# A change to a kernel

A Trainium2 kernel in raw Bass. Each change is traced through the code before it is run; then its result is given, and at the end why.

## The inputs

The reference program's inputs, by name, type and shape:

~~~text
L0_attn_x: float32 [1, 2048, 512]
L0_attn_w_qkv: float32 [1536, 512]
L0_attn_b_qkv: float32 [1536]
L0_attn_w_out: float32 [512, 512]
L0_attn_b_out: float32 [512]
L0_ffn_gate_W_packed: int32 [4096, 256]
L0_ffn_gate_scales: float32 [4096, 16]
L0_ffn_up_W_packed: int32 [4096, 256]
L0_ffn_up_scales: float32 [4096, 16]
L0_ffn_down_W_packed: int32 [512, 2048]
L0_ffn_down_scales: float32 [512, 128]
~~~

## The kernel

This version passes the check below. Parts that the changes do not touch are left out, as marked.

~~~python
from contextlib import ExitStack
import concourse.bass as bass
from concourse import mybir
ALU = mybir.AluOpType
ACT = mybir.ActivationFunctionType
AX = mybir.AxisListType
F32 = mybir.dt.float32
F32R = mybir.dt.float32r
F16 = mybir.dt.float16
BF16 = mybir.dt.bfloat16
I32 = mybir.dt.int32
P = 128
TOKENS = 2048
D = 512
KT = D // P
TB = 512
# ... lines 17 to 22 left out
GATE, UP, DOWN = 0, 1, 2
FP4_BLOCK = 32
SCALE_ROWS = 8
# ... lines 26 to 33 stand in the diff
GELU_A = 0.044715
GELU_C = 0.7978845608028654
FFN_BACK = CODE * CODE * CODE * 0.25
# ... lines 37 to 39 left out
def cols(i, n):
    return slice(i * n, (i + 1) * n)
def split_products(pe, out, w_high, w_low, x_high, x_low, first, last):
    pe.matmul(out, w_high, x_high, start=first, stop=False, skip_group_check=True)
    pe.matmul(out, w_high, x_low, start=False, stop=False, skip_group_check=True)
    return pe.matmul(out, w_low, x_high, start=False, stop=last, skip_group_check=True)
QUARTERS = TB // P
def quarter(j):
    return slice(j * HD, (j + 1) * HD)
class NormConstants:
    def __init__(self, nc, ctx):
        self.averager = ctx.enter_context(nc.sbuf_tensor("averager", [P, HD], F32))
        self.eps = ctx.enter_context(nc.sbuf_tensor("eps", [P, 1], F32))
        self.spreaders = ctx.enter_context(nc.sbuf_tensor("spreaders", [P, QUARTERS, P], F32))
        self.mean = ctx.enter_context(nc.sbuf_tensor("mean", [P, P], F32))
        self.std = ctx.enter_context(nc.sbuf_tensor("std", [P, P], F32))
        self.ready = ctx.enter_context(nc.semaphore("constants_ready"))
    def fill(self, dve):
# ... lines 58 to 61 left out
        for j in range(QUARTERS):
            dve.memset(self.spreaders[j * HD:j * HD + 1, j, :], 1.0).then_inc(self.ready, 1)
    def wait(self, engine):
        engine.wait_ge(self.ready, 3 + QUARTERS)
class Norm:
    def __init__(self, nc, ctx, tag, x, x_high, x_low, centred, squares, constants, mean_bank, var_bank, x_loaded):
        def sem(name):
            return ctx.enter_context(nc.semaphore(f"{tag}_{name}"))
# ... lines 70 to 87 left out
    def quarter_sums(self, pe, bank, tile, k):
        for j in range(QUARTERS):
            last = pe.matmul(bank[quarter(j), 0:P], self.averager[:], tile[:, cols(j, P)],
                             start=(k == 0), stop=(k == KT - 1), skip_group_check=True)
        return last
    def spread(self, pe, bank, quarters):
        for j in range(QUARTERS):
            last = pe.matmul(bank[:, cols(j, P)], self.spreaders[:, j, :], quarters[:], start=True, stop=True,
                             skip_group_check=True)
        return last
    def sums(self, pe, tb):
# ... lines 99 to 102 left out
        for k in range(KT):
            last = self.quarter_sums(pe, self.mean_bank[tb % 2], self.x[:, k, cols(tb, TB)], k)
        last.then_inc(self.sums_ready, 1)
    def take_mean(self, act, tb):
# ... lines 107 to 109 left out
        act.activation(self.mean[:], self.mean_bank[tb % 2][:, 0:P], ACT.Copy).then_inc(self.mean_taken, 1)
    def spread_mean(self, pe, tb):
        pe.wait_ge(self.mean_taken, tb + 1)
        self.spread(pe, self.mean_bank[tb % 2], self.mean).then_inc(self.mean_ready, 1)
# ... lines 114 to 127 left out
    def variance(self, pe, tb):
        if tb >= 2:
            pe.wait_ge(self.normed_ready, KT * (tb - 1))
        for k in range(KT):
            pe.wait_ge(self.squares_ready, KT * tb + k + 1)
            last = self.quarter_sums(pe, self.var_bank[tb % 2], self.squares[:, k, :], k)
        last.then_inc(self.variance_ready, 1)
# ... lines 135 to 140 left out
    def invert(self, dve, tb):
        dve.wait_ge(self.std_ready, tb + 1)
        dve.reciprocal(self.std[:], self.std[:]).then_inc(self.rstd_ready, 1)
    def spread_inverse(self, pe, tb):
        pe.wait_ge(self.rstd_ready, tb + 1)
        self.spread(pe, self.var_bank[tb % 2], self.std).then_inc(self.spread_ready, 1)
    def scale(self, dve, tb):
        dve.wait_ge(self.spread_ready, tb + 1)
        for k in range(KT):
            tile = self.centred[tb % 2][:, k, :]
            dve.tensor_tensor(tile, tile, self.var_bank[tb % 2], ALU.mult).then_inc(self.normed_ready, 1)
# ... lines 152 to 156 left out
    def low(self, pool, tb):
        for k in range(KT):
            pool.wait_ge(self.high_ready, KT * tb + k + 1)
            pool.tensor_tensor(self.x_low[:, k, cols(tb, TB)], self.centred[tb % 2][:, k, :],
                               f32(self.x_high[:, k, cols(tb, TB)]), ALU.subtract).then_inc(self.low_ready, 1)
def ffn(nc, tag, x, bank, constants, packed, scales, x_in, x_out):
    with ExitStack() as ctx:
        def sb(name, shape, dtype):
            return ctx.enter_context(nc.sbuf_tensor(f"{tag}_{name}", shape, dtype))
        def sem(name):
            return ctx.enter_context(nc.semaphore(f"{tag}_{name}"))
# ... lines 168 to 173 left out
        with ExitStack() as overlaid:
            def norm_sb(name, shape):
                return overlaid.enter_context(nc.sbuf_tensor(f"{tag}_{name}", shape, F32))
# ... lines 177 to 209 left out
        block = ctx.enter_context(nc.Block())
        @block.sync
        def _(sp):
# ... lines 213 to 217 left out
            if x_in is not None:
                sp.dma_start(x[:, :, cols(0, TB)], x_in[:, :, cols(0, TB)]).then_inc(x_loaded[0], 16)
            for piece in range(NPIECE):
                load_words(0, piece)
            if x_in is not None:
                for tb in range(1, NTB):
                    sp.dma_start(x[:, :, cols(tb, TB)], x_in[:, :, cols(tb, TB)]).then_inc(x_loaded[tb], 16)
# ... lines 225 to 228 left out
            if x_out is not None:
                for tb in range(NTB):
                    for k in range(KT):
                        st = NTB * (NGROUP - 1) + tb
                        sp.wait_ge(down_free, KT * st + KT + k + 1)
                        sp.dma_start(x_out[:, k, cols(tb, TB)], x[:, k, cols(tb, TB)]).then_inc(stored, 16)
                sp.wait_ge(stored, 16 * NTB * KT)
        @block.tensor
        def _(pe):
            def gate_up_part(gg, s, tb, m, piece, first=False, norm=False):
# ... lines 239 to 243 left out
                for k in range(KT):
# ... lines 245 to 248 left out
                    last = split_products(
# ... lines 250 to 252 left out
                if piece == UP:
                    last.then_inc(gate_up_ready, 1)
# ... lines 255 to 260 left out
            def down(gg, s, tb):
# ... lines 262 to 264 left out
                for k in range(KT):
                    pe.wait_ge(down_free, 32 * gg + (16 * s + 4 * tb + k + 1))
                    for m in range(2):
                        last = split_products(
# ... lines 269 to 271 left out
                    last.then_inc(down_ready, 1)
# ... lines 273 to 321 left out
        def _(dve):
            def unpack(gg, s, piece, first=False):
# ... lines 324 to 342 left out
                dve.tensor_tensor(weight[:, q % 2, :, :], halves,
                                  word_scales[:, piece, :].unsqueeze(1).broadcast_to([P, 2, PIECE]),
                                  ALU.mult).then_inc(weight_ready, 1)
# ... lines 346 to 361 left out
            def add_down(gg, s, tb):
                for k in range(KT):
                    dve.wait_ge(down_ready, 32 * gg + (16 * s + 4 * tb + k + 1))
                    dve.scalar_tensor_tensor(out=x[:, k, cols(tb, TB)], in0=down_bank[k],
                                             scalar=FFN_BACK, in1=x[:, k, cols(tb, TB)],
                                             op0=ALU.mult, op1=ALU.add).then_inc(down_free, 1)
# ... lines 368 to 419 left out
        def _(act):
# ... lines 421 to 425 left out
            def gelu_tiles(gg, s, tb, tiles=range(2), after_down=None):
                for m in tiles:
# ... lines 428 to 436 left out
                    act.activation(inner[:, tb % 2, m, 0, :], product[m], ACT.Copy).then_inc(inner_high_ready, 1)
# ... lines 438 to 478 left out
            with act.Fori(1, NGROUP // 2 - 1) as gg:
# ... lines 480 to 483 left out
        @block.gpsimd
        def _(pool):
# ... lines 486 to 490 left out
            def gelu_tiles(gg, s, tb, tiles=range(2)):
                for m in tiles:
# ... lines 493 to 520 left out
            group(0, 1, False)
            with pool.Fori(1, NGROUP // 2 - 1) as gg:
                group(gg, 0, False)
# ... lines 524 to 556 stand in the diff
         for item in [("chunk", t)] + ([("rows", ROWS_AT[t])] if t in ROWS_AT else [])]
# ... lines 558 to 563 stand in the diff
        return ITEMS_BEFORE.index(item)
    return len(ITEMS_BEFORE) + len(ITEMS) * during + ITEMS.index(item)
def item_at(place):
# ... lines 567 to 572 left out
class Heads:
    STACK = 3 * HD
    ROWS = STACK + 2
    LOAD = 7 * 16
    def __init__(self, nc, ctx, max_bank, qk_parts, v_parts):
        def sb(name, shape, dtype):
            return ctx.enter_context(nc.sbuf_tensor(name, shape, dtype))
        def sem(name):
            return ctx.enter_context(nc.semaphore(name))
        self.queries, self.keys, self.values = [], [], []
        with ExitStack() as overlaid:
            self.norm_centred = overlaid.enter_context(nc.sbuf_tensor("qkv_centred", [P, 2, KT, TB], F32))
        self.add_slot(nc, ctx)
        self.max_bank, self.qk_parts, self.v_parts = max_bank, qk_parts, v_parts
# ... lines 587 to 592 stand in the diff
        self.key_mask = sb("key_mask", [P, P], F32)
        self.query_mask = sb("query_mask", [P, TB], F32)
        self.masked = sb("masked", [P, 2, TB], F32)
        self.token = sb("token", [P, len(DIAGONAL)], F32)
        self.key_mask_b = sb("key_mask_b", [P, P], BF16)
        with ExitStack() as overlaid:
            self.wv = overlaid.enter_context(nc.sbuf_tensor("wv", [P, KT, D], F32))
# ... lines 600 to 605 stand in the diff
        self.max_scores_ready = sem("max_scores_ready")
        self.max_taken = sem("max_taken")
        self.max_steps = sem("max_steps")
        self.max_parts_ready = sem("max_parts_ready")
        self.rows_in_bank = sem("rows_in_bank")
        self.rows_ready = sem("rows_ready")
    def add_slot(self, nc, ctx):
# ... lines 613 to 622 stand in the diff
                         self.qk_parts[part, bass.ds(h * HD, HD), :]).then_inc(self.loaded[i], 16)
# ... lines 624 to 630 stand in the diff
        if before < 0:
            return
        (kind, j), s = item_at(before)
        if kind == "chunk":
            pe.wait_ge(self.max_taken, 120 * hp + (SLOTS * s + j + 1))
        else:
            pe.wait_ge(self.rows_ready, 12 * hp + (NTB * s + RANK[j] + 1))
    def max_chunk(self, pe, hp, s, m):
# ... lines 639 to 643 left out
        width = TB if c < b else (qt % 4 + 1) * P
        out = self.max_bank[max_bank_of(s, ("chunk", m))]
        last = pe.matmul(out[:, 0:width], self.queries[i][0:self.STACK, cols(qt, P)],
                         self.keys[i][0:self.STACK, c * TB:c * TB + width], start=True, stop=True,
                         skip_group_check=True)
        last.then_inc(self.max_scores_ready, 1)
    def rows(self, pe, hp, s, b, alone=False):
        pe.wait_ge(self.max_parts_ready, 12 * hp + (4 * s + RANK[b] + 1))
        if not alone:
            self.wait_for_max_bank(pe, hp, s, ("rows", b))
        for j in range(4):
            last = pe.matmul(self.max_bank[max_bank_of(s, ("rows", b))][0:2, cols(j, P)],
                             self.max_parts[:, b % 2, j, :], self.ident_r[:],
                             start=True, stop=True, skip_group_check=True)
        last.then_inc(self.rows_in_bank, 1)
    def take_max(self, dve, hp, s, m):
        b, qt, c = CHUNKS[m]
        dve.wait_ge(self.max_scores_ready, 120 * hp + (SLOTS * s + m + 1))
        width = TB if c < b else (qt % 4 + 1) * P
        scores = self.max_bank[max_bank_of(s, ("chunk", m))][:, 0:width]
# ... lines 664 to 666 left out
        else:
            d = DIAGONAL.index(m)
            if d >= 2:
                dve.wait_ge(self.max_taken, 120 * hp + (SLOTS * s + DIAGONAL[d - 2] + 1))
            elif s >= 1:
                dve.wait_ge(self.max_taken, 120 * hp + (SLOTS * (s - 1) + DIAGONAL[d - 2] + 1))
            dve.memset(self.token[:, d:d + 1], 0.0)
            dve.tensor_tensor_reduce(out=self.masked[:, d % 2, 0:width], in0=scores, in1=self.query_mask[:, TB - width:TB],
                                     scale=1.0, scalar=MASKED, op0=ALU.add, op1=ALU.max,
                                     accum_out=chunk_max).then_inc(self.max_taken, 1)
    def split_max(self, dve, hp, s, b):
        n = 4 * s + RANK[b]
        dve.wait_ge(self.max_taken, 120 * hp + (SLOTS * s + LAST_CHUNK[b] + 1))
# ... lines 680 to 688 left out
    def store_rows(self, act, hp, s, b):
        act.wait_ge(self.rows_in_bank, 12 * hp + (4 * s + RANK[b] + 1))
        act.activation(self.queries[s % 3][self.STACK:self.ROWS, cols(b, TB)],
                       self.max_bank[max_bank_of(s, ("rows", b))][0:2, :], ACT.Copy).then_inc(self.rows_ready, 1)
# ... lines 693 to 701 left out
def project_in(nc, x, bank, constants, w_v, b_v, w_qk, b_qk, qk_parts, v_parts, heads):
    with ExitStack() as ctx:
        def sb(name, shape, dtype):
            return ctx.enter_context(nc.sbuf_tensor(name, shape, dtype))
        def sem(name):
            return ctx.enter_context(nc.semaphore(name))
        ITEM_BANKS = 4
# ... lines 709 to 736 left out
        block = ctx.enter_context(nc.Block())
        @block.sync
        def _(sp):
# ... lines 740 to 743 left out
            for tt in range(TT):
                sp.wait_ge(full_ready, tt + 1)
                sp.dma_start(v_parts[:, :, tt, :].rearrange("h p c -> p h c"),
                             f32(parts[:, tt % ITEM_BANKS, 0, :]).rearrange("p (h c) -> p h c", c=HD))\
                  .then_inc(stored[tt % ITEM_BANKS], 16)
            def store_tile(ep, s, tb):
                sp.wait_ge(part_low_ready, 8 * ep + (4 * s + tb + 1))
                sp.dma_start(
                    qk_parts[:, bass.ds(P * ep + s * D, P), cols(tb, TB)].rearrange("l e t -> e l t"),
# ... lines 753 to 756 left out
            for i in range(ITEM_BANKS):
                sp.wait_ge(stored[i], 16 * (TT + 2 * NTB) // ITEM_BANKS)
# ... lines 759 to 763 left out
            with sp.Fori(2, NTILES // 2) as ep:
# ... lines 765 to 767 left out
            for s in range(ITEM_BANKS):
                sp.wait_ge(stored[s], 16 * (TT + NTILES * NTB) // ITEM_BANKS)
        @block.tensor
        def _(pe):
            def value_items(tts):
                for tt in tts:
# ... lines 774 to 776 left out
                    for k in range(KT):
                        if token_tile == 0:
                            pe.wait_ge(n.low_ready, KT * tb + k + 1)
                        pe.matmul(bank[tt % ITEM_BANKS], x_high[:, k, cols(tt, P)], wv_high[:, k, :],
                                  start=(k == 0), stop=False)
                        pe.matmul(bank[tt % ITEM_BANKS], x_low[:, k, cols(tt, P)], wv_high[:, k, :],
                                  start=False, stop=False)
                        last = pe.matmul(bank[tt % ITEM_BANKS], x_high[:, k, cols(tt, P)], wv_low[:, k, :],
                                         start=False, stop=(k == KT - 1))
                    last.then_inc(item_ready, 1)
            n.sums(pe, 0)
            n.spread_mean(pe, 0)
            n.sums(pe, 1)
            n.spread_mean(pe, 1)
            n.variance(pe, 0)
            n.sums(pe, 2)
            n.spread_mean(pe, 2)
            n.spread_inverse(pe, 0)
            n.sums(pe, 3)
# ... lines 796 to 809 left out
            value_items(range(10, TT))
            for ep in range(NTILES // 2):
                for s in range(2):
                    pe.wait_ge(wt_low_ready, 2 * ep + (s + 1))
                    for tb in range(NTB):
                        pe.wait_ge(full_ready, 8 * ep + (TT + 4 * s + tb - ITEM_BANKS + 1))
                        for k in range(KT):
                            last = split_products(pe, bank[tb], wt_high[s][:, k, :], wt_low[s][:, k, :],
                                                  x_high[:, k, cols(tb, TB)], x_low[:, k, cols(tb, TB)],
                                                  k == 0, k == KT - 1)
                        last.then_inc(item_ready, 1)
# ... lines 821 to 827 stand in the diff
        @block.vector
        def _(dve):
# ... lines 830 to 856 left out
            value_items(range(10, TT))
# ... lines 858 to 860 left out
            dve.tensor_copy(heads.ident_r[:], heads.ident[:]).then_inc(heads.constants_ready, 1)
            dve.tensor_copy(heads.ident_b[:], heads.ident[:]).then_inc(heads.constants_ready, 1)
            dve.tensor_copy(heads.key_mask_b[:], heads.key_mask[:]).then_inc(heads.constants_ready, 1)
            for ep in range(NTILES // 2):
                for s in range(2):
                    for tb in range(NTB):
                        i = TT + 4 * s + tb
# ... lines 868 to 873 left out
                        for kind, j in head_items_after(ep, s, tb):
                            if kind == "chunk":
# ... lines 876 to 878 left out
        @block.scalar
        def _(act):
            def tile_high(ep, s):
                act.wait_ge(item_ready, 8 * ep + (TT + 4 * (s - 1)))
                act.activation(wt_high[s][:], wt[:, bass.ds(2 * ep + s, 1), :, :].rearrange("p o k c -> p (o k) c"),
                               ACT.Copy).then_inc(wt_high_ready, 1)
            def pair(ep, last_pair):
                for s in range(2):
                    if not (last_pair and s == 1):
                        tile_high(ep + s, 1 - s)
                    for tb in range(NTB):
                        i = TT + 4 * s + tb
                        act.wait_ge(full_ready, 8 * ep + (i + 1))
                        act.wait_ge(stored[tb], 32 * ep + 16 * (i // ITEM_BANKS))
                        act.activation(parts[:, tb, 0, :], full[:, tb % 2, :], ACT.Copy)\
                           .then_inc(part_high_ready, 1)
                        for kind, j in head_items_after(ep, s, tb):
                            if kind == "rows":
# ... lines 897 to 900 left out
            act.activation(wv_high[:], wv[:], ACT.Copy).then_inc(wv_high_ready, 1)
# ... lines 902 to 914 left out
            act.activation(wt_high[0][:], wt[:, 0, :, :], ACT.Copy).then_inc(wt_high_ready, 1)
            n.standard_deviation(act, 3)
            n.high(act, 3)
            for ep in range(NTILES // 2):
                pair(ep, ep == NTILES // 2 - 1)
        @block.gpsimd
        def _(pool):
            def tile_low(ep, s):
                pool.wait_ge(wt_high_ready, 2 * ep + (s + 1))
                pool.tensor_tensor(wt_low[s][:],
                                   wt[:, bass.ds(2 * ep + s, 1), :, :].rearrange("p o k c -> p (o k) c"),
                                   f32(wt_high[s][:]), ALU.subtract)\
                    .then_inc(wt_low_ready, 1)
            def pair(ep, last_pair):
# ... lines 929 to 953 left out
            with pool.Fori(0, NTILES // 2 - 1) as ep:
                pair(ep, False)
            pair(NTILES // 2 - 1, True)
HPT = P // HD
EARLY_HEADS = range(0, HEADS - HPT)
# ... lines 959 to 977 stand in the diff
            return ctx.enter_context(nc.sbuf_tensor(name, shape, dtype))
        def sem(name):
            return ctx.enter_context(nc.semaphore(name))
        self.wo_high = sb("wo_high", [P, KT, D], F32R)
        with ExitStack() as overlaid:
            self.wo = overlaid.enter_context(nc.sbuf_tensor("wo", [P, KT, D], F32))
        self.wo_low = sb("wo_low", [P, KT, D], F32R)
        self.out_bias = sb("out_bias", [P, KT], F32)
        self.inverse_all = sb("inverse_all", [P, HEADS * TOKENS // P], F32)
        with ExitStack() as overlaid:
            self.from_heads = overlaid.enter_context(nc.sbuf_tensor("from_heads", [P, UNITS, TB], F32))
        self.normed_low = sb("normed_low", [P, UNITS, TB], F32R)
        self.normed_high = sb("normed_high", [P, UNITS, TB], F32R)
        self.inverse = sb("inverse", [P, UNITS, TB], F32)
        self.last_inverse = sb("last_inverse", [P, TB], F32)
# ... lines 993 to 999 left out
        self.unit_loaded = [sem(f"unit_loaded{i}") for i in range(UNITS)]
        self.scaled = sem("scaled")
        self.last_inverse_ready = sem("last_inverse_ready")
# ... lines 1003 to 1010 left out
    def rows(self, n):
        return P - HD if STEPS[n][1] == LATE_K else P
def load_from_heads(queue, o, o_heads, n):
    b, k = STEPS[n]
    queue.dma_start(o.from_heads[0:o.rows(n), n % UNITS, :], o_heads[k * P:k * P + o.rows(n), cols(b, TB)])\
         .then_inc(o.unit_loaded[n % UNITS], 16)
def load_inverse(queue, o, inverses, n):
    b, k = STEPS[n]
    heads = o.rows(n) // HD
    queue.dma_start(o.inverse[0:o.rows(n), n % UNITS, :],
                    inverses[k * HPT:k * HPT + heads, cols(b, TB)].unsqueeze(1).broadcast_to([heads, HD, TB]))\
         .then_inc(o.unit_loaded[n % UNITS], 16)
def move_sums(queue, o, dram, heads, to_chip, moved):
    tile, per_row = o.inverse_tile(heads)
    rows = dram[heads[0]:heads[-1] + 1].rearrange("h t -> (h t)").rearrange("(a t) -> a t", t=per_row)
    queue.dma_start(tile if to_chip else rows, rows if to_chip else tile).then_inc(moved, 16)
def attention(nc, x, bank, o_heads, sums, inverses, w_out, b_out, heads, o):
    with ExitStack() as ctx:
        def sb(name, shape, dtype):
            return ctx.enter_context(nc.sbuf_tensor(name, shape, dtype))
        def sem(name):
            return ctx.enter_context(nc.semaphore(name))
# ... lines 1033 to 1065 stand in the diff
            store(HEADS - 4, 0)
            heads.load(sp, HEADS - 1, 0)
            wait_for_stores(len(EARLY_HEADS))
            move_sums(sp, o, sums, EARLY_HEADS, True, o.sums_loaded)
            for n in range(UNITS):
                load_from_heads(sp, o, o_heads, n)
            store(HEADS - 4, 1)
# ... lines 1073 to 1075 left out
            for n in range(UNITS):
                load_inverse(sp, o, inverses, n)
            store(HEADS - 4, 2)
            wait_for_stores(LAST)
            move_sums(sp, o, sums, LATE_HEADS, True, o.sums_loaded)
# ... lines 1081 to 1083 left out
            for n in range(UNITS, len(STEPS)):
                sp.wait_ge(o.tile_done, KT * (n - UNITS + 1))
                load_from_heads(sp, o, o_heads, n)
                load_inverse(sp, o, inverses, n)
        @block.tensor
        def _(pe):
# ... lines 1090 to 1101 stand in the diff
                width = (b + 1) * TB - q0
                last = pe.matmul(score_bank_of(s, u)[:, 0:width], keys[i][0:ROWS, cols(kt, P)],
                                 queries[i][0:ROWS, q0:q0 + width], start=True, stop=(kt < 4 * b),
                                 skip_group_check=True)
                if kt < 4 * b:
                    last.then_inc(scores_ready, 1)
            def masks(s, u):
# ... lines 1109 to 1130 stand in the diff
                    of, u = divmod(t + AHEAD, SLOTS)
                    scores(hp, s + of, u)
                    masks_of(s + of, u, False)
                    heads.max_chunk(pe, hp, s + 1, t)
                    if t in ROWS_AT:
# ... lines 1136 to 1143 stand in the diff
                first = g == 0 and n == 0 or g > 0 and n == LAST_OF_GROUP[g - 1] + 1
                pe.wait_ge(o.scaled_low, n + 1)
                if n == 0:
                    pe.wait_ge(o.wo_low_ready, 1)
                    pe.wait_ge(heads.max_taken, SLOTS * HEADS)
                    pe.wait_ge(heads.rows_ready, NTB * HEADS)
                for f in range(KT):
                    if first and g >= 1 and g != 6:
                        pe.wait_ge(o.x_updated, KT * (5 if g == 7 else g - 1) + f + 1)
                    split_products(pe, bank[f if g == 6 else 4 + f], o.wo_high[:, k, cols(f, P)],
                                   o.wo_low[:, k, cols(f, P)], o.normed_high[:, n % UNITS, :],
                                   o.normed_low[:, n % UNITS, :], first, n == LAST_OF_GROUP[g])\
                        .then_inc(o.tile_done, 1)
            def last_head(hp):
                for t in range(SLOTS):
                    u = t + AHEAD
                    if u < SLOTS:
                        scores(hp, 0, u)
                        masks_of(0, u, False)
                    if t in ROWS_AT and ROWS_AT[t] in OWN_ROWS:
                        heads.rows(pe, hp, 0, ROWS_AT[t], alone=True)
                    if u < SLOTS:
                        masks_of(0, u, True)
# ... lines 1167 to 1180 stand in the diff
            last_head(HEADS // 3)
        @block.vector
        def _(dve):
            def head(hp, s):
                for m in range(SLOTS):
                    heads.take_max(dve, hp, s + 1, m)
                    if m == LAST_CHUNK[CHUNKS[m][0]]:
                        heads.split_max(dve, hp, s + 1, CHUNKS[m][0])
            heads.fill_ones(dve, 2)
            def scale(n):
# ... lines 1191 to 1207 stand in the diff
                if g == 0:
                    dve.wait_ge(o.bias_loaded, 16)
                for f in range(KT):
                    dve.wait_ge(o.tile_done, KT * n + f + 1)
                    tile = x[:, f, cols(b, TB)]
                    product = bank[f if g == 6 else 4 + f]
                    if k == LATE_K:
                        dve.tensor_tensor(tile, product, tile, ALU.add).then_inc(o.x_updated, 1)
                    else:
                        dve.scalar_tensor_tensor(out=tile, in0=product, scalar=o.out_bias[:, f:f + 1], in1=tile,
                                                 op0=ALU.add, op1=ALU.add).then_inc(o.x_updated, 1)
            def invert(hs, moved):
# ... lines 1220 to 1226 stand in the diff
            head(HEADS // 3 - 1, 1)
            invert(EARLY_HEADS, 1)
            head(HEADS // 3 - 1, 2)
            for n in range(6):
                scale(n)
            invert(LATE_HEADS, 2)
            scale(6)
            scale(7)
# ... lines 1235 to 1246 stand in the diff
            scale(14)
            scale(15)
            update(4)
            last_head_out(1)
            last_head_out(0)
            update(5)
            update(6)
            update(7)
# ... lines 1255 to 1275 stand in the diff
                    exps(hp, s + of, u)
                    if t in ROWS_AT:
                        heads.store_rows(act, hp, s + (ROWS_AT[t] not in OWN_ROWS), ROWS_AT[t])
                    if t % BATCH == BATCH - 1:
                        take_outs(hp, s, t)
            def high(n):
                act.wait_ge(o.scaled, scaled_at(n))
                act.activation(o.normed_high[:, n % UNITS, :], o.from_heads[:, n % UNITS, :], ACT.Copy)\
                   .then_inc(o.scaled_high, 1)
            def last_head(hp):
                for t in range(SLOTS):
                    if t + AHEAD < SLOTS:
                        exps(hp, 0, t + AHEAD)
                    if t in ROWS_AT and ROWS_AT[t] in OWN_ROWS:
                        heads.store_rows(act, hp, 0, ROWS_AT[t])
# ... lines 1291 to 1297 stand in the diff
                exps(0, 0, u)
            with act.Fori(0, HEADS // 3) as hp:
                for s in range(3):
                    head(hp, s)
            act.wait_ge(o.wo_loaded, 16)
            act.activation(o.wo_high[:], o.wo[:], ACT.Copy).then_inc(o.wo_high_ready, 1)
# ... lines 1304 to 1312 stand in the diff
                pool.wait_ge(o.scaled_high, n + 1)
                pool.tensor_tensor(o.normed_low[:, n % UNITS, :], o.from_heads[:, n % UNITS, :],
                                   f32(o.normed_high[:, n % UNITS, :]), ALU.subtract).then_inc(o.scaled_low, 1)
def attend(nc, x, bank, constants, w_v, b_v, w_qk, b_qk, w_out, b_out, qk_parts, v_parts, o_heads, sums, inverses):
    with ExitStack() as ctx:
        heads = Heads(nc, ctx, bank[4:8], qk_parts, v_parts)
        project_in(nc, x, bank, constants, w_v, b_v, w_qk, b_qk, qk_parts, v_parts, heads)
        o = OutProjection(nc, ctx)
        attention(nc, x, bank, o_heads, sums, inverses, w_out, b_out, heads, o)
def build(nc, x_in, packed, scales, w_v, b_v, w_qk, b_qk, w_out, b_out, out):
    def scratch(name, shape):
        return nc.dram_tensor(name, shape, F32, kind="Internal").ap()
    qk_parts = scratch("qk_parts", (2, 2 * D, TOKENS))
    v_parts = scratch("v_parts", (HEADS, P, TT, HD))
    o_heads = scratch("o_heads", (D, TOKENS))
    sums = scratch("sums", (HEADS, TOKENS))
    inverses = scratch("inverses", (HEADS, TOKENS))
    with ExitStack() as ctx:
        x = ctx.enter_context(nc.sbuf_tensor("x", [P, KT, TOKENS], F32))
        psum = ctx.enter_context(nc.psum_tensor("psum", [P, 8, TB], F32))
        bank = [psum[:, i, :] for i in range(8)]
        constants = NormConstants(nc, ctx)
        ffn(nc, "ffn1", x, bank, constants, packed, scales, x_in, None)
        attend(nc, x, bank, constants, w_v, b_v, w_qk, b_qk, w_out, b_out, qk_parts, v_parts, o_heads, sums, inverses)
# ... lines 1337 to 1372 left out
def kernel(**inputs):
# ... lines 1374 to 1378 left out
    args = [nc.dram_tensor(name, a.shape, mybir.dt.from_np(a.dtype), kind="ExternalInput").ap()
            for name, a in arrays.items()]
    out = nc.dram_tensor("out", (P, KT, TOKENS), F32, kind="ExternalOutput").ap()
# ... lines 1382 to 1385 left out
~~~

## The check

Each version is built for the chip and then run in the instruction-level simulator with its race detector on. The run must end, and the outputs must be finite and agree with the reference within bounds. A version can fail by a data race, a semaphore race, a deadlock, NaN or inf, wrong values, a read of memory that it has not written, or a refusal by the build. The simulator fills memory that was never written with NaN and refuses most reads of bytes that still belong to an earlier tile.

## Change 1, to the kernel above

~~~diff
--- before.py
+++ after.py
@@ -26,8 +26,6 @@
 HEADS = 16
 HD = D // HEADS
 TT = TOKENS // P
-VCOLS = HD + 1
-LANE = 64
 SM_SCALE = 1.0 / float(HD) ** 0.5
 EPS = 1e-5
 CODE = 2.0 ** 14
@@ -524,33 +522,21 @@
                 group(gg, 1, False)
             group(NGROUP // 2 - 1, 0, False)
             group(NGROUP // 2 - 1, 1, True)
-def tiles_of_block(b):
-    diagonal = [4 * b + 3 - j for j in range(4)]
-    if b < 2:
-        return list(range(4 * b + 4))
-    spread = [kt for j in range(4) for kt in (2 * j, 2 * j + 1, diagonal[j])]
-    return spread + list(range(8, 4 * b))
-LANES = [[(b, kt) for b in lane for kt in tiles_of_block(b)] for lane in ((3, 0), (2, 1))]
-TILES = [tile for pair in zip(*LANES) for tile in pair]
 BLOCKS = (3, 2, 1, 0)
+TILES = [(b, kt) for b in BLOCKS for kt in range(4 * b + 4)]
 RANK = {b: BLOCKS.index(b) for b in BLOCKS}
 CHUNKS = [(b, qt, c) for b in BLOCKS for qt in range(4 * b, 4 * b + 4) for c in range(b + 1)]
 SLOTS = len(TILES)
 FIRST_OF_BLOCK = [[tile[0] for tile in TILES].index(b) for b in BLOCKS]
-LAST_OF_BLOCK = [max(t for t in range(SLOTS) if TILES[t][0] == b) for b in BLOCKS]
 LAST_CHUNK = {b: max(m for m in range(SLOTS) if CHUNKS[m][0] == b) for b in BLOCKS}
-LANE_OF = {b: lane for lane in range(2) for b, _ in LANES[lane]}
-OUTS = [(2,), (3,), (1, 0)]
-OUT_DONE = [max(t for t in range(SLOTS) if TILES[t][0] in blocks) for blocks in OUTS]
-OUTS_BEFORE = {3: 0, 2: 0, 1: 1, 0: 2}
+OUT_DONE = [max(t for t in range(SLOTS) if TILES[t][0] == b) for b in BLOCKS]
+NOUT = len(BLOCKS)
 SCORE_BANKS = 3
 BATCH = 4
 AHEAD = BATCH
-RING = 2 * BATCH
+RING = 3 * BATCH
 DIAGONAL_TILES = [t for t in range(SLOTS) if TILES[t][1] >= 4 * TILES[t][0]]
-ORDER = [t for j in range(0, SLOTS, BATCH)
-         for t in sorted(range(j, j + BATCH), key=lambda t: (t in DIAGONAL_TILES, t not in DIAGONAL_TILES and t % 2, t))]
-FIRST_SCORE = [u for u in range(SLOTS) if TILES[ORDER[u]][0] not in [TILES[t][0] for t in ORDER[:u]]]
+BATCHES = SLOTS // BATCH
 ROWS_AT = {3: 0, 19: 3, 31: 2, 39: 1}
 OWN_ROWS = (0,)
 ITEMS = [item for t in range(SLOTS)
@@ -558,6 +544,20 @@
 ITEMS_BEFORE = [item for item in ITEMS if item[0] == "chunk" or item[1] not in OWN_ROWS]
 MAX_BANKS = 4
 DIAGONAL = [m for m in range(SLOTS) if CHUNKS[m][2] == CHUNKS[m][0]]
+def rows_of_values(q):
+    return quarter(QUARTERS - 1 - q)
+def rows_of_sums(q, last_head):
+    return rows_of_values(q) if last_head else quarter(q)
+def diagonal_rounds():
+    for r in range(BATCH + 1):
+        for lane in range(QUARTERS):
+            q = QUARTERS - 1 - lane
+            if r <= q:
+                yield "values", q, r
+            else:
+                yield "sums", lane, r - q - 1
+def out_columns(b):
+    return cols(RANK[b] % 2, 2 * P)
 def place_of(s, item):
     during = s if item[0] == "rows" and item[1] in OWN_ROWS else s - 1
     if during < 0:
@@ -587,6 +587,7 @@
         self.chunk_max = sb("chunk_max", [P, 2, 4, NTB], F32)
         self.minus_max = sb("minus_max", [P, 2, 4], F32)
         self.max_parts = sb("max_parts", [P, 2, 4, 2], F32R)
+        self.ones = sb("ones", [P, HD], F32)
         self.ident = sb("ident", [P, P], F32)
         self.ident_r = sb("ident_r", [P, P], F32R)
         self.ident_b = sb("ident_b", [P, P], BF16)
@@ -600,6 +601,7 @@
             self.wv_high = overlaid.enter_context(nc.sbuf_tensor("wv_high", [P, KT, D], F32R))
             self.wv_low = overlaid.enter_context(nc.sbuf_tensor("wv_low", [P, KT, D], F32R))
         self.add_slot(nc, ctx)
+        self.left_free = sb("left_free", [P, TB], F32)
         self.filled = sem("filled")
         self.constants_ready = sem("heads_constants_ready")
         self.loaded = [sem(f"head_loaded{i}") for i in range(3)]
@@ -613,10 +615,11 @@
         i = len(self.queries)
         self.queries.append(ctx.enter_context(nc.sbuf_tensor(f"queries{i}", [self.ROWS, TOKENS], F32R)))
         self.keys.append(ctx.enter_context(nc.sbuf_tensor(f"keys{i}", [self.ROWS, TOKENS], F32R)))
-        self.values.append(ctx.enter_context(nc.sbuf_tensor(f"values{i}", [P, TT, LANE], F32)))
+        self.values.append(ctx.enter_context(nc.sbuf_tensor(f"values{i}", [P, TT, HD], F32)))
     def fill_ones(self, engine, i):
         engine.memset(f32(self.keys[i][self.STACK:self.ROWS, :]), 1.0).then_inc(self.constants_ready, 1)
-        engine.memset(self.values[i][:, :, HD:LANE], 1.0).then_inc(self.constants_ready, 1)
+        if i == 0:
+            engine.memset(self.ones[:], 1.0).then_inc(self.constants_ready, 1)
     def load(self, sp, h, i):
         for part, row in ((0, 0), (1, HD), (0, 2 * HD)):
             sp.dma_start(f32(self.queries[i][row:row + HD, :]),
@@ -624,7 +627,7 @@
         for part, row in ((0, 0), (0, HD), (1, 2 * HD)):
             sp.dma_start(f32(self.keys[i][row:row + HD, :]),
                          self.qk_parts[part, bass.ds(h * HD + D, HD), :]).then_inc(self.loaded[i], 16)
-        sp.dma_start(self.values[i][:, :, 0:HD],
+        sp.dma_start(self.values[i][:],
                      self.v_parts[bass.ds(h, 1)].rearrange("o p t c -> (o p) t c")).then_inc(self.loaded[i], 16)
     def wait_for_max_bank(self, pe, hp, s, item):
         before = place_of(s, item) - MAX_BANKS
@@ -821,7 +824,7 @@
                         for kind, j in head_items_after(ep, s, tb):
                             if kind == "chunk":
                                 if j == 0:
-                                    pe.wait_ge(heads.constants_ready, 7)
+                                    pe.wait_ge(heads.constants_ready, 6)
                                 heads.max_chunk(pe, 0, 0, j)
                             else:
                                 heads.rows(pe, 0, 0, j)
@@ -959,19 +962,19 @@
 LATE_HEADS = range(HEADS - HPT, HEADS - 1)
 LAST = HEADS - 1
 LATE_K = KT - 1
-STEPS = [(b, k) for b in (2, 3, 1) for k in range(LATE_K)] + [(2, LATE_K), (3, LATE_K)]
+STEPS = [(b, k) for b in (3, 2, 1) for k in range(LATE_K)] + [(3, LATE_K), (2, LATE_K)]
 STEPS += [(0, k) for k in range(LATE_K)] + [(1, LATE_K), (0, LATE_K)]
 STEPS_AT = {1: [0], 2: [1], 3: [2], 4: [3], 5: [4], 6: [5], 7: [6, 7], 8: [8, 9], 9: [10]}
 BEHIND = range(11, len(STEPS))
 UNITS = 8
 LAST_OF_GROUP = [2, 5, 8, 9, 10, 13, 14, 15]
-LAST_HEAD_OUT = (2, 3, 1, 0)
-SCALED = [0, 1, 2, 3, 4, 5, 6, 7, 8, 9, "block 2", 10, 11, 12, "block 3", 13, 14, 15, "block 1", "block 0"]
+LAST_HEAD_OUT = (3, 2, 1, 0)
+SCALED = [0, 1, 2, 3, 4, 5, 6, 7, 8, 9, "block 3", 10, 11, 12, "block 2", 13, 14, 15, "block 1", "block 0"]
 def group_of(n):
     return min(g for g in range(len(LAST_OF_GROUP)) if n <= LAST_OF_GROUP[g])
 def scaled_at(n):
     b, k = STEPS[n]
-    return SCALED.index(f"block {b}" if k == LATE_K else n) + 1
+    return QUARTERS * (SCALED.index(f"block {b}" if k == LATE_K else n) + 1)
 class OutProjection:
     def __init__(self, nc, ctx):
         def sb(name, shape, dtype):
@@ -1033,33 +1036,33 @@
         heads.add_slot(nc, ctx)
         ROWS, queries, keys, values = heads.ROWS, heads.queries, heads.keys, heads.values
         probs = sb("probs", [P, RING, TB], F32)
-        heads_out = sb("heads_out", [P, 2, TB], F32)
-        start = sb("start", [P, 4], F32)
+        heads_out = sb("heads_out", [P, NOUT, 2, P], F32)
+        start = sb("start", [P, 7], F32)
         score_bank, out_bank = bank[0:SCORE_BANKS], bank[SCORE_BANKS]
         scores_ready = sem("scores_ready")
         probs_ready = sem("probs_ready")
         out_ready = sem("out_ready")
         out_free = sem("out_free")
-        out_stored = [sem(f"out_stored{e}") for e in range(len(OUTS))]
+        out_stored = [sem(f"out_stored{e}") for e in range(NOUT)]
         block = ctx.enter_context(nc.Block())
         @block.sync
         def _(sp):
-            def store(h0, s, outs=range(len(OUTS))):
-                for e in outs:
-                    sp.wait_ge(out_free, 3 * h0 + (3 * s + e + 1 + 3))
-                    for b in OUTS[e]:
-                        row = LANE_OF[b] * LANE
-                        sp.dma_start(o_heads[bass.ds(h0 * HD + s * HD, HD), cols(b, TB)],
-                                     heads_out[row:row + HD, e // 2, :]).then_inc(out_stored[e], 16)
-                        sp.dma_start(sums[bass.ds(h0 + s, 1), cols(b, TB)],
-                                     heads_out[row + HD:row + VCOLS, e // 2, :]).then_inc(out_stored[e], 16)
+            def store(h0, s):
+                for e in range(NOUT):
+                    b = BLOCKS[e]
+                    sp.wait_ge(out_free, NOUT * h0 + (NOUT * s + e + 1 + 2))
+                    for q in range(QUARTERS):
+                        sp.dma_start(o_heads[bass.ds(h0 * HD + s * HD, HD), b * TB + q * P:b * TB + (q + 1) * P],
+                                     heads_out[rows_of_values(q), e, 0, :]).then_inc(out_stored[e], 16)
+                    sp.dma_start(sums[bass.ds(h0 + s, 1), cols(b, TB)].rearrange("o (q t) -> (o q) t", q=QUARTERS),
+                                 heads_out[0:P:HD, e, 1, :]).then_inc(out_stored[e], 16)
             def wait_for_stores(heads_stored):
-                for e in range(len(OUTS)):
-                    sp.wait_ge(out_stored[e], 32 * len(OUTS[e]) * (heads_stored + 1))
+                for e in range(NOUT):
+                    sp.wait_ge(out_stored[e], 80 * (heads_stored + 1))
             heads.load(sp, 2, 2)
             sp.dma_start(o.wo[:], w_out).then_inc(o.wo_loaded, 16)
             sp.dma_start(o.out_bias[:], b_out).then_inc(o.bias_loaded, 16)
-            with sp.Fori(0, HEADS // 3 - 1) as hp:
+            for hp in range(HEADS // 3 - 1):
                 for s in range(3):
                     store(3 * hp, s)
                     heads.load(sp, 3 * hp + (s + 3), s)
@@ -1090,12 +1093,12 @@
             def score_bank_of(s, u):
                 return score_bank[(SLOTS * s + u) % SCORE_BANKS]
             def scores(hp, s, u, first=False):
-                b, kt = TILES[ORDER[u]]
+                b, kt = TILES[u]
                 i = s % 3
-                if u in FIRST_SCORE:
+                if u in FIRST_OF_BLOCK:
                     pe.wait_ge(heads.rows_ready, 12 * hp + (4 * s + RANK[b] + 1))
                     if s == 2 and u == 0:
-                        pe.wait_ge(heads.constants_ready, 9)
+                        pe.wait_ge(heads.constants_ready, 7)
                 if not (first and u < SCORE_BANKS):
                     pe.wait_ge(probs_ready, 120 * hp + (SLOTS * s + u - SCORE_BANKS + 1))
                 q0 = max(b * TB, kt * P)
@@ -1109,22 +1112,38 @@
                 for v in (u - 1, u):
                     pe.matmul(score_bank_of(s, v)[:, 0:P], heads.ident_b[:], heads.key_mask_b[:],
                               start=False, stop=True, skip_group_check=True).then_inc(scores_ready, 1)
-            def with_values(hp, s, t, columns=VCOLS):
+            def value_lane(s, t, q):
                 b, kt = TILES[t]
-                i = s % 3
-                if t in FIRST_OF_BLOCK:
-                    pe.wait_ge(out_free, 9 * hp + (3 * s + OUTS_BEFORE[b] + 3))
-                if t % BATCH == 0:
-                    pe.wait_ge(probs_ready, 120 * hp + (SLOTS * s + t + BATCH))
-                off = max(0, kt * P - b * TB)
-                row = t % 2 * LANE
-                last = pe.matmul(out_bank[row:row + columns, off:TB], values[i][:, kt, 0:columns],
-                                 probs[:, (SLOTS * s + t) % RING, 0:TB - off], start=(t in FIRST_OF_BLOCK),
-                                 stop=(t in LAST_OF_BLOCK), skip_group_check=True)
-                if t in OUT_DONE:
+                col = (q - max(0, kt - 4 * b)) * P
+                return pe.matmul(out_bank[rows_of_values(q), out_columns(b)][:, 0:P], values[s % 3][:, kt, :],
+                                 probs[:, (SLOTS * s + t) % RING, col:col + P], start=(t in FIRST_OF_BLOCK),
+                                 stop=(t in OUT_DONE), skip_group_check=True)
+            def sum_lane(b, tile, q, j, last_head=False):
+                col = (q - j) * P
+                return pe.matmul(out_bank[rows_of_sums(q, last_head), out_columns(b)][:, P:2 * P], heads.ones[:],
+                                 tile[:, col:col + P], start=False, stop=False, skip_group_check=True)
+            def meet_batch(hp, s, i, last_head=False):
+                t0 = BATCH * i
+                b = TILES[t0][0]
+                tiles = [probs[:, (SLOTS * s + t0 + j) % RING, :] for j in range(BATCH)]
+                if t0 in FIRST_OF_BLOCK:
+                    pe.wait_ge(out_free, 3 * NOUT * hp + (NOUT * s + RANK[b] + 1))
+                pe.wait_ge(probs_ready, 120 * hp + (SLOTS * s + t0 + BATCH))
+                diagonal = t0 in DIAGONAL_TILES
+                if diagonal and not last_head:
+                    for kind, q, j in diagonal_rounds():
+                        last = value_lane(s, t0 + j, q) if kind == "values" else sum_lane(b, tiles[j], q, j)
+                else:
+                    for j in range(BATCH):
+                        for q in range(j if diagonal else 0, QUARTERS):
+                            last = value_lane(s, t0 + j, q)
+                    for j in range(BATCH):
+                        for q in range(j if diagonal else 0, QUARTERS):
+                            last = sum_lane(b, tiles[j], q, j if diagonal else 0, last_head)
+                if t0 + BATCH - 1 in OUT_DONE:
                     last.then_inc(out_ready, 1)
             def masks_of(s, u, in_batch):
-                if ORDER[u] in DIAGONAL_TILES and ORDER[u] % 2 == 1 and (u % BATCH == BATCH - 1) == in_batch:
+                if u in DIAGONAL_TILES and u % 2 == 1 and (u % BATCH == BATCH - 1) == in_batch:
                     masks(s, u)
             def head(hp, s):
                 for t in range(SLOTS):
@@ -1136,8 +1155,7 @@
                         heads.rows(pe, hp, s + (ROWS_AT[t] not in OWN_ROWS), ROWS_AT[t])
                     masks_of(s + of, u, True)
                     if t % BATCH == BATCH - 1:
-                        for v in range(t + 1 - BATCH, t + 1):
-                            with_values(hp, s, v)
+                        meet_batch(hp, s, t // BATCH)
             def project(n):
                 k = STEPS[n][1]
                 g = group_of(n)
@@ -1167,14 +1185,11 @@
                     if t % BATCH == BATCH - 1:
                         for n in STEPS_AT.get(t // BATCH, []):
                             project(n)
-                        for v in range(t + 1 - BATCH, t + 1):
-                            with_values(hp, 0, v, columns=LANE)
+                        meet_batch(hp, 0, t // BATCH, last_head=True)
                 for n in BEHIND:
                     project(n)
             for u in range(AHEAD):
                 scores(0, 0, u, first=True)
-                if ORDER[u] in DIAGONAL_TILES and ORDER[u] % 2 == 1:
-                    masks(0, u)
             with pe.Fori(0, HEADS // 3) as hp:
                 for s in range(3):
                     head(hp, s)
@@ -1191,17 +1206,17 @@
                 unit = n % UNITS
                 dve.wait_ge(o.unit_loaded[unit], 32 * (n // UNITS + 1))
                 tile = o.from_heads[0:o.rows(n), unit, :]
-                dve.tensor_tensor(tile, tile, o.inverse[0:o.rows(n), unit, :], ALU.mult).then_inc(o.scaled, 1)
+                dve.tensor_tensor(tile, tile, o.inverse[0:o.rows(n), unit, :], ALU.mult).then_inc(o.scaled, QUARTERS)
             def last_head_out(b):
-                e = [b in blocks for blocks in OUTS].index(True)
+                e = RANK[b]
                 n = STEPS.index((b, LATE_K))
-                row = LANE_OF[b] * LANE
-                dve.wait_ge(out_free, 3 * LAST + e + 1 + 3)
-                dve.reciprocal(o.last_inverse[row:row + HD, :], heads_out[row + HD:row + LANE, e // 2, :])\
-                   .then_inc(o.last_inverse_ready, 1)
+                dve.wait_ge(out_free, NOUT * LAST + e + 1 + 2)
+                dve.reciprocal(o.last_inverse[:, cols(e, P)], heads_out[:, e, 1, :]).then_inc(o.last_inverse_ready, 1)
                 dve.wait_ge(o.last_inverse_ready, LAST_HEAD_OUT.index(b) + 1)
-                dve.tensor_tensor(o.from_heads[P - HD:P, n % UNITS, :], heads_out[row:row + HD, e // 2, :],
-                                  o.last_inverse[row:row + HD, :], ALU.mult).then_inc(o.scaled, 1)
+                for q in range(QUARTERS):
+                    dve.tensor_tensor(o.from_heads[P - HD:P, n % UNITS, cols(q, P)],
+                                      heads_out[rows_of_values(q), e, 0, :],
+                                      o.last_inverse[rows_of_values(q), cols(e, P)], ALU.mult).then_inc(o.scaled, 1)
             def update(g):
                 n = LAST_OF_GROUP[g]
                 b, k = STEPS[n]
@@ -1220,7 +1235,7 @@
                 tile, _ = o.inverse_tile(hs)
                 dve.wait_ge(o.sums_loaded, 16 * moved)
                 dve.reciprocal(tile, tile).then_inc(o.inverse_ready, 1)
-            with dve.Fori(0, HEADS // 3 - 1) as hp:
+            for hp in range(HEADS // 3 - 1):
                 for s in range(3):
                     head(hp, s)
             head(HEADS // 3 - 1, 0)
@@ -1235,12 +1250,12 @@
             update(0)
             scale(8)
             scale(9)
-            last_head_out(2)
+            last_head_out(3)
             update(1)
             scale(10)
             scale(11)
             scale(12)
-            last_head_out(3)
+            last_head_out(2)
             scale(13)
             update(2)
             update(3)
@@ -1255,21 +1270,19 @@
         @block.scalar
         def _(act):
             def exps(hp, s, u):
-                t = ORDER[u]
-                b, kt = TILES[t]
+                b, kt = TILES[u]
                 width = TB - max(0, kt * P - b * TB)
                 act.wait_ge(scores_ready, 120 * hp + (SLOTS * s + u + 1))
-                act.activation(probs[:, (SLOTS * s + t) % RING, 0:width], score_bank[(SLOTS * s + u) % SCORE_BANKS][:, 0:width],
+                act.activation(probs[:, (SLOTS * s + u) % RING, 0:width],
+                               score_bank[(SLOTS * s + u) % SCORE_BANKS][:, 0:width],
                                ACT.Exp, scale=SM_SCALE).then_inc(probs_ready, 1)
-            def take_out(hp, s, e, columns=VCOLS):
-                act.wait_ge(out_ready, 9 * hp + (3 * s + e + 1))
-                act.wait_ge(out_stored[e], 96 * len(OUTS[e]) * hp + 32 * len(OUTS[e]) * (s + 1))
-                rows = slice(min(LANE_OF[b] for b in OUTS[e]) * LANE, max(LANE_OF[b] for b in OUTS[e]) * LANE + columns)
-                act.activation(heads_out[rows, e // 2, :], out_bank[rows, :], ACT.Copy).then_inc(out_free, 1)
-            def take_outs(hp, s, t, columns=VCOLS):
-                for e in range(len(OUTS)):
-                    if t - BATCH < OUT_DONE[e] <= t:
-                        take_out(hp, s, e, columns)
+            def take_out(hp, s, e):
+                act.wait_ge(out_ready, 3 * NOUT * hp + (NOUT * s + e + 1))
+                act.wait_ge(out_stored[e], 240 * hp + 80 * (s + 1))
+                act.activation(heads_out[:, e, :, :], out_bank[:, out_columns(BLOCKS[e])], ACT.Copy).then_inc(out_free, 1)
+            def take_outs(hp, s, t):
+                if t in OUT_DONE:
+                    take_out(hp, s, OUT_DONE.index(t))
             def head(hp, s):
                 for t in range(SLOTS):
                     of, u = divmod(t + AHEAD, SLOTS)
@@ -1291,7 +1304,7 @@
                     if t % BATCH == BATCH - 1:
                         for n in STEPS_AT.get(t // BATCH + 1, BEHIND[:3]):
                             high(n)
-                        take_outs(hp, 0, t, columns=LANE)
+                        take_outs(hp, 0, t)
                 for n in BEHIND[3:]:
                     high(n)
             for u in range(AHEAD):
@@ -1304,9 +1317,9 @@
             last_head(HEADS // 3)
         @block.gpsimd
         def _(pool):
-            pool.memset(start[:, 0:1], 0.0).then_inc(out_free, 3)
-            for e in range(len(OUTS)):
-                pool.memset(start[:, e + 1:e + 2], 0.0).then_inc(out_stored[e], 32 * len(OUTS[e]))
+            pool.memset(start[:, 0:1], 0.0).then_inc(out_free, 2)
+            for e in range(NOUT):
+                pool.memset(start[:, e + 1:e + 2], 0.0).then_inc(out_stored[e], 80)
             pool.wait_ge(o.wo_high_ready, 1)
             pool.tensor_tensor(o.wo_low[:], o.wo[:], f32(o.wo_high[:]), ALU.subtract).then_inc(o.wo_low_ready, 1)
             for n in range(len(STEPS)):
~~~

### Trace

1. Hunks in order.
 - Constants: `VCOLS`, `LANE` go. `TILES` becomes block-major, `OUT_DONE` has one entry per block, `NOUT=4`, `RING` goes 8 to 12, `ORDER` goes.
 - New row and column helpers for bank 3: `rows_of_values`, `rows_of_sums`, `diagonal_rounds`, `out_columns`.
 - `Heads`: new `ones` and `left_free`; `values` is `[P,TT,HD]`; `fill_ones` and the `constants_ready` counts change.
 - Output projection: block order 3,2,1,0; `scaled` counts in fours.
 - `heads_out` is `[P,4,2,P]`, five stores per block into `out_stored[e]`.
 - PE: `value_lane`, `sum_lane`, `meet_batch`; prologue masks go.
 - DVE: `last_head_out` in four products. The SP and DVE loops are unrolled.
 - ACT: `exps` without `ORDER`, `take_out` over 128 partitions by 256 columns.
 - Pool: initial `out_free` 2 and `out_stored` 80.

2. Tables. HD = 512/16 = 32. `TILES` gives 16+12+8+4 = 40 = `SLOTS`, `FIRST_OF_BLOCK` = 0,16,28,36 and `OUT_DONE` = 15,27,35,39. Each batch of four lies in one block. The last batch of a block is its diagonal.

3. Does every probability column meet the right query quarter? A diagonal tile j is stored from column 0 with width 512-128j, and `(q - max(0, kt - 4*b)) * P` undoes that shift. For q=3, j=2 the column is 128, width 256 available. In `diagonal_rounds`, lane 3 has q=0: values r=0, then sums of quarter 3 for j=0..3. Lane 0 has q=3: values r=0..3, then one sum for quarter 0. Lane 1 gives values 0..2 and sums j=0,1. Each product appears once.

4. Do the flags keep the sums? `start=(t in FIRST_OF_BLOCK)` clears the bits of a 2 KiB bank on one quadrant. The Trainium skill's PSUM page says data stays and a following matmul without the flag overwrites clear elements. For block 0, round 0 issues the start in all four quadrants before any sum. In other blocks all values precede the sums. The finished half keeps its data. Every element of the 256 columns gets written, so `take_out` reads no unwritten bytes.

5. Constants: three copies, `fill_ones(0)` 2, `fill_ones(1)` 1 make 6, matching `wait_ge(heads.constants_ready, 6)`. Slot 2 adds 1, matching 7. `ones` is behind the same wait of 6. The call that fills slot 0 is in omitted lines, but the old count 7 requires it.

6. Ring. `exps` of u overwrites tile u-12. `scores(u)` is issued at t=u-4. Tile u-12 was consumed no later than t=u-9, earlier on the PE, whose matmuls complete in order. 120 and 12 divide evenly, so the head loop keeps its slots.

7. Masks. Tile 13 and tile 15 call `masks`, which covers the pairs 12,13 and 14,15. `scores(15)` waits for the exp of 12, already masked at t=9. The first four tiles are 0..3 of block 3, none diagonal, so the removed prologue masks are not needed.

8. Stores. Per block, four value DMAs and one sums DMA give 80. `take_out` waits `240*hp + 80*(s+1)`; for head 15 that is 1280, i.e. the initial 80 plus 15 heads. `wait_for_stores(12)` asks 1040 after head 12's store has been issued, but those stores waited on a `take_out` that itself waited for 1040. Sums sit at rows 0,32,64,96, and `heads_out[0:P:HD, e, 1, :]` takes these in dim 0 in order of q.

9. Last head. `rows_of_sums(q, True)` places sums with their values, so both inputs of the product share a quadrant. `scaled_at` is 4 times the place; `scale` adds 4 and `last_head_out` adds 4 ones. The SCALED order equals the DVE call order: 9, block 3, 10, 11, 12, block 2, 13, 14, 15, block 1, block 0.

10. `activation` gets `[P,2,P]` out and `[P,256]` in. Both hold 256 elements per partition. Whether the builder demands equal ranks is not shown. Space: probs +8192, `left_free` +2048, values -6144, `ones` +128; the total cannot be formed.

11. Bank 3 sharing. With n = 4h+e, `meet_batch` starts block n once `out_free` reaches n+1, so only outs up to n-2 are surely taken. May ACT read half n-1 while PE writes half n? The columns differ, but bank and quadrants are the same, and the PSUM page says a different address there still collides. In an ordinary head, block 2 starts at t=19 after `scores(23)`, which waited for the exp of 20. ACT issues that exp after `take_out` at t=15, and its queue is strict FIFO. The head boundary closes likewise through `scores(7)` of the next head.

12. In `last_head`, t=36..39 have u ≥ 40, so no scores are issued. `meet_batch` of batch 9 waits `out_free` ≥ 60+3+1 = 64, which means 62 outs, e=0 and e=1 only. It also waits for `probs_ready` 640, the exp of 39, which ACT issues at t=35 before `take_outs(0, 35)`. Could `project(10)` order it? That needs `high(10)`, issued at t=35 also before `take_outs`. Its `x_updated` wait needs `update(3)`, and DVE reaches `last_head_out(1)` only after that. None waits for `out_free` 65. So ACT's read of block 1's half and PE's first writes of block 0 in bank 3, all four quadrants, have no order.

13. Time between them: `project(10)` puts twelve 512-column matmuls after `out_ready` 63, while the copy moves 256 columns. An actual overlap is unlikely; only an order-based check sees it. `project(14)`, which also writes bank 3, is closed by `high(14)` standing after `take_outs(0, 39)`.

14. Weighing: arithmetic, counts, flags and ring agree. The one open place is the bank 3 pair of step 12, unordered on the printed waits. If the detector judges bank conflicts by ordering, a bank conflict is forecast; if by bytes or simulated time, the version should pass.

Verdict before the run: it fails with a data race (chance of passing: 46 in 100).

### Result

The version failed with a data race.

~~~text
PsumBankConflict: PSUM bank conflict (core 0): Activation READ(psum) and the earlier PE WRITE(psum) both use PSUM bank 3, partitions 0-31, and nothing orders them: the earlier instruction is PE instruction #11764 and engine Activation is only synchronized with PE instructions through #11748.
Prior Instruction I-8698 :  PE Matmult out=[dt.float32@psum_set+1792:[[4096, 32], [1, 128]]] in=[dt.float32@probs_set+384:[[6144, 128], [1, 128]], dt.float32@values0_set:[[512, 128], [1, 32]]] start_tensor_calc=True stop_tensor_calc=False tile_size=(128, 32) tile_position=(0, 0) 
Current Instruction I-11725 : ACT Activation wait:S[out_stored2]>=1280 out=[dt.float32@heads_out_set+512:[[1024, 128], [1, 256]]] in=[dt.float32@psum_set+1536:[[4096, 128], [1, 256]], 0, 1, 0] func=ActivationFunctionType.Copy  update:S[out_free]++1
~~~

## Why change 1 failed

Another version passed the same check. Against the failing version:

~~~diff
--- before.py
+++ after.py
@@ -556,8 +556,6 @@
                 yield "values", q, r
             else:
                 yield "sums", lane, r - q - 1
-def out_columns(b):
-    return cols(RANK[b] % 2, 2 * P)
 def place_of(s, item):
     during = s if item[0] == "rows" and item[1] in OWN_ROWS else s - 1
     if during < 0:
@@ -1050,7 +1048,7 @@
             def store(h0, s):
                 for e in range(NOUT):
                     b = BLOCKS[e]
-                    sp.wait_ge(out_free, NOUT * h0 + (NOUT * s + e + 1 + 2))
+                    sp.wait_ge(out_free, NOUT * h0 + (NOUT * s + e + 1 + 1))
                     for q in range(QUARTERS):
                         sp.dma_start(o_heads[bass.ds(h0 * HD + s * HD, HD), b * TB + q * P:b * TB + (q + 1) * P],
                                      heads_out[rows_of_values(q), e, 0, :]).then_inc(out_stored[e], 16)
@@ -1115,31 +1113,30 @@
             def value_lane(s, t, q):
                 b, kt = TILES[t]
                 col = (q - max(0, kt - 4 * b)) * P
-                return pe.matmul(out_bank[rows_of_values(q), out_columns(b)][:, 0:P], values[s % 3][:, kt, :],
+                return pe.matmul(out_bank[rows_of_values(q), 0:P], values[s % 3][:, kt, :],
                                  probs[:, (SLOTS * s + t) % RING, col:col + P], start=(t in FIRST_OF_BLOCK),
                                  stop=(t in OUT_DONE), skip_group_check=True)
-            def sum_lane(b, tile, q, j, last_head=False):
+            def sum_lane(tile, q, j, last_head=False):
                 col = (q - j) * P
-                return pe.matmul(out_bank[rows_of_sums(q, last_head), out_columns(b)][:, P:2 * P], heads.ones[:],
+                return pe.matmul(out_bank[rows_of_sums(q, last_head), P:2 * P], heads.ones[:],
                                  tile[:, col:col + P], start=False, stop=False, skip_group_check=True)
             def meet_batch(hp, s, i, last_head=False):
                 t0 = BATCH * i
-                b = TILES[t0][0]
                 tiles = [probs[:, (SLOTS * s + t0 + j) % RING, :] for j in range(BATCH)]
                 if t0 in FIRST_OF_BLOCK:
-                    pe.wait_ge(out_free, 3 * NOUT * hp + (NOUT * s + RANK[b] + 1))
+                    pe.wait_ge(out_free, 3 * NOUT * hp + (NOUT * s + FIRST_OF_BLOCK.index(t0) + 1))
                 pe.wait_ge(probs_ready, 120 * hp + (SLOTS * s + t0 + BATCH))
                 diagonal = t0 in DIAGONAL_TILES
                 if diagonal and not last_head:
                     for kind, q, j in diagonal_rounds():
-                        last = value_lane(s, t0 + j, q) if kind == "values" else sum_lane(b, tiles[j], q, j)
+                        last = value_lane(s, t0 + j, q) if kind == "values" else sum_lane(tiles[j], q, j)
                 else:
                     for j in range(BATCH):
                         for q in range(j if diagonal else 0, QUARTERS):
                             last = value_lane(s, t0 + j, q)
                     for j in range(BATCH):
                         for q in range(j if diagonal else 0, QUARTERS):
-                            last = sum_lane(b, tiles[j], q, j if diagonal else 0, last_head)
+                            last = sum_lane(tiles[j], q, j if diagonal else 0, last_head)
                 if t0 + BATCH - 1 in OUT_DONE:
                     last.then_inc(out_ready, 1)
             def masks_of(s, u, in_batch):
@@ -1210,7 +1207,7 @@
             def last_head_out(b):
                 e = RANK[b]
                 n = STEPS.index((b, LATE_K))
-                dve.wait_ge(out_free, NOUT * LAST + e + 1 + 2)
+                dve.wait_ge(out_free, NOUT * LAST + e + 1 + 1)
                 dve.reciprocal(o.last_inverse[:, cols(e, P)], heads_out[:, e, 1, :]).then_inc(o.last_inverse_ready, 1)
                 dve.wait_ge(o.last_inverse_ready, LAST_HEAD_OUT.index(b) + 1)
                 for q in range(QUARTERS):
@@ -1279,7 +1276,7 @@
             def take_out(hp, s, e):
                 act.wait_ge(out_ready, 3 * NOUT * hp + (NOUT * s + e + 1))
                 act.wait_ge(out_stored[e], 240 * hp + 80 * (s + 1))
-                act.activation(heads_out[:, e, :, :], out_bank[:, out_columns(BLOCKS[e])], ACT.Copy).then_inc(out_free, 1)
+                act.activation(heads_out[:, e, :, :], out_bank[:, 0:2 * P], ACT.Copy).then_inc(out_free, 1)
             def take_outs(hp, s, t):
                 if t in OUT_DONE:
                     take_out(hp, s, OUT_DONE.index(t))
@@ -1317,7 +1314,7 @@
             last_head(HEADS // 3)
         @block.gpsimd
         def _(pool):
-            pool.memset(start[:, 0:1], 0.0).then_inc(out_free, 2)
+            pool.memset(start[:, 0:1], 0.0).then_inc(out_free, 1)
             for e in range(NOUT):
                 pool.memset(start[:, e + 1:e + 2], 0.0).then_inc(out_stored[e], 80)
             pool.wait_ge(o.wo_high_ready, 1)
~~~

The message names the ACT copy of block 1 in the last head. Its wait `out_stored2 >= 1280` is 240*5 + 80, and `psum_set+1536` is columns 0 to 255 of bank 3. The PE write at `+1792` = 3*512 + 256 is the `start` matmul of block 0, tile 36, q=3: probs slot 36 % 12 = 0, column 384, quadrant 0.

`meet_batch` waits for `out_free` 60+3+1 = 64. Since Pool starts the semaphore at 2, that is met after 62 copies, before the third copy of this head. `out_columns` gives the two blocks different halves but one bank. In earlier heads `scores(u)` waits for an exp queued behind the copy. At t=39 of the last head no scores are issued, and `high(10)` precedes `take_outs`.

The rule comes from the PSUM page and the message: two engines on one bank × quadrant need an order, whatever the columns. The repair's `memset(...).then_inc(out_free, 1)` makes 64 mean 63 copies, the block 1 copy included. That is a cure; dropping `out_columns` and lowering the other waits by one follow from it.

On a chip nothing orders the pair either, and an overlap raises `PSUM_COLLISION` and corrupts data. The twelve matmuls of `project(10)` make an overlap unlikely, but they guarantee nothing; not run.

The trace in hindsight. The forecast was right. Step 12 decided it: 64 minus the initial 2 is 62 copies, and neither `high(10)` nor `update(3)` brings in the copy of block 1; the message names exactly this pair. Step 4 is false in "In other blocks all values precede the sums": that holds for their non-diagonal batches, but tiles 12 to 15, 24 to 27 and 32 to 35 go through `diagonal_rounds`, which mixes them. Its conclusion stands, because the starts come in each block's first batch. Step 5 inferred the slot 0 fill from left-out lines. The result settles step 14's doubt: the detector judges bank conflicts by ordering. The pass of the repaired version, which keeps the shapes of step 10's copy, removes that step's doubt about operand ranks for the build.

To carry over. When two accumulation groups alternate between halves of one PSUM bank and the free count lets the writer run one evacuation ahead, check at every place, above all the last iteration where the score matmuls stop, that some other wait orders the evacuating read before the next group's first write.
